# A change to a kernel

A Trainium2 kernel in raw Bass. Each change is traced through the code before it is run; then its result is given, and at the end why.

## The inputs

From the reference program:

~~~python
kernel_name = 'mk_perceiver_d2_seqx_r2_dd84e4'
~~~

The reference program's inputs, by name, type and shape:

~~~text
x: float32 [1, 512, 512]
ctx_1024: float32 [1, 8192, 512]
pos_BxS2: int32 [1, 8192]
mask_Bx1xSxS2_ik1: int32 [1, 1, 512, 8192]
L0_xattn_Wv: float32 [32, 32]
L0_xattn_Wk: float32 [32, 32]
L0_xattn_Wq: float32 [32, 32]
L0_xattn_Wo: float32 [512, 512]
L0_xattn_bo: float32 [512]
L0_attn_in_proj_w: float32 [512, 2048]
L0_attn_conv_w: float32 [1024, 4]
L0_attn_conv_b: float32 [1024]
L0_attn_x_proj_w: float32 [1024, 64]
L0_attn_dt_proj_w: float32 [32, 1024]
L0_attn_dt_proj_b: float32 [1024]
L0_attn_A_log: float32 [1024, 16]
L0_attn_D: float32 [1024]
L0_attn_out_proj_w: float32 [1024, 512]
L0_attn_ln_g: float32 [512]
L0_attn_ln_b: float32 [512]
L0_ffn_gate_w: float32 [8, 512]
L0_ffn_gate_bias: float32 [8]
L0_ffn_Wu: float32 [8, 2048, 512]
L0_ffn_bu: float32 [8, 2048]
L0_ffn_Wd: float32 [8, 512, 2048]
L0_ffn_bd: float32 [8, 512]
L0_ffn_sWu: float32 [2048, 512]
L0_ffn_sbu: float32 [2048]
L0_ffn_sWd: float32 [512, 2048]
L0_ffn_sbd: float32 [512]
L1_xattn_Wq: float32 [512, 512]
L1_xattn_Wk: float32 [512, 512]
L1_xattn_Wv: float32 [512, 512]
L1_xattn_Wo: float32 [512, 512]
L1_xattn_bo: float32 [512]
L1_attn_slope_rate: float32 [8, 1, 1]
L1_attn_qkvu_w: float32 [2048, 512]
L1_attn_qkvu_b: float32 [2048]
L1_attn_out_w: float32 [512, 512]
L1_attn_out_b: float32 [512]
L1_attn_theta: float32 [8, 1, 64]
L1_ffn_w_qkv: float32 [512, 1536]
L1_ffn_w_o: float32 [512, 512]
L1_ffn_g1: float32 [512]
L1_ffn_b1: float32 [512]
L1_ffn_wg: float32 [512, 8]
L1_ffn_w1: float32 [8, 512, 2048]
L1_ffn_bb1: float32 [8, 2048]
L1_ffn_w2: float32 [8, 2048, 512]
L1_ffn_bb2: float32 [8, 512]
L1_ffn_g2: float32 [512]
L1_ffn_b2: float32 [512]
~~~

## The kernel

This version passes the check below. Parts that the changes do not touch are left out, as marked.

~~~python
from contextlib import ExitStack
import concourse.bass as bass
from concourse import mybir
F32 = mybir.dt.float32
F32R = mybir.dt.float32r
BF16 = mybir.dt.bfloat16
F8 = mybir.dt.float8e4
I32 = mybir.dt.int32
ALU = mybir.AluOpType
ACT = mybir.ActivationFunctionType
AXIS_X = mybir.AxisListType.X
P = 128
T = 512
D = 512
S2 = 8192
TT = T // P
DT = D // P
H = 16
DH = D // H
E = 8
FF = 2048
BIG = 2.0 ** 67
NEG_BIG = -BIG
# ... lines 24 to 29 stand in the diff
DIN = 1024
NST = 16
DTR = 32
GT = DIN // P
NH = 4
# ... lines 35 to 37 left out
NU = FF // (FU * P)
class Kernel:
    def __init__(self, nc, ins, out, ctx):
# ... lines 41 to 43 left out
        self.ctx = ctx
        self.live, self.old, self.cleared = [], [], []
        self.ntmp = 0
        self.ident = self.sbuf(ctx, "ident", [P, P], F32)
        self.ident_big = self.sbuf(ctx, "ident_big", [P, P], BF16)
        self.ones = self.sbuf(ctx, "ones", [P, P], F32)
        self.x = self.sbuf(ctx, "x", [P, TT, D], F32)
        self.xnT = self.sbuf(ctx, "xnT", [P, DT, T], F32)
        self.psum = ctx.enter_context(nc.psum_tensor("psum", [P, 8, 512], F32))
    def bank(self, n):
        return self.psum[:, n, :]
    def sbuf(self, ctx, name, shape, dt):
        self.ntmp += 1
        return ctx.enter_context(self.nc.sbuf_tensor(f"{name}_{self.ntmp}", shape, dt))
    def sem(self, name, keep=False):
        self.ntmp += 1
        s = self.nc.alloc_semaphore(name=f"{name}_{self.ntmp}")
        if not keep:
            self.live.append(s)
        return s
    def clear_old(self, e):
        for s in self.old:
            e.sem_clear(s)
        self.cleared, self.old = self.old, []
    def block_over(self):
        for s in self.cleared:
            self.nc.release_semaphore(s)
        self.cleared, self.old, self.live = [], self.live, []
    def dram(self, name, shape):
        return self.nc.dram_tensor(name, shape, F32, kind="Internal").ap()
def matmuls(e, out, terms, start=True, stop=True):
    ins = None
    for n, (lhsT, rhs) in enumerate(terms):
        ins = e.matmul(out, lhsT, rhs, start=start and n == 0, stop=stop and n == len(terms) - 1)
    return ins
# ... lines 79 to 84 left out
        def _(e):
            e.dma_start(k.x[:], k.i["x"].rearrange("o (i p) d -> p (o i) d", p=P)).then_inc(s_x, 16)
            e.wait_ge(s_x, 16)
            k.clear_old(e)
# ... lines 89 to 99 left out
class Norm:
    def __init__(self, k, ctx):
# ... lines 102 to 112 left out
        self.s_xT = k.sem("s_ln_xT")
    def dve_variance(self, v, src):
# ... lines 115 to 121 left out
    def act_root(self, a):
        a.wait_ge(self.s_var, 1)
        a.activation(self.rstd[:], self.rstd[:], ACT.Sqrt).then_inc(self.s_root, 1)
    def dve_rows(self, v, dst, src):
        v.wait_ge(self.s_root, 1)
        v.reciprocal(self.rstd[:], self.rstd[:]).then_inc(self.s_rec, 1)
        v.wait_ge(self.s_rec, 1)
        for i in range(TT):
            v.tensor_scalar(dst[:, i, :], src[:, i, :], self.mv[:, i, 0:1], self.rstd[:, i:i + 1], ALU.subtract,
                            ALU.mult).then_inc(self.s_rows, 1)
# ... lines 132 to 142 left out
    def pe_turn(self, p, src):
# ... lines 144 to 151 left out
    def dve_turned(self, v, dst, gain=None):
# ... lines 153 to 162 left out
def prepare_context(k, mask_k, spare, m4, comb, wq0, wk0, xn, x_rows):
    nc, i = k.nc, k.i
    k.k0 = [k.dram(f"k0_{n}", [D, S2]) for n in ("hi", "lo")]
    k.k1 = [k.dram(f"k1_{n}", [D, S2]) for n in ("hi", "lo")]
    k.v1 = k.dram("v1_heads", [H, P, KT * DH])
    with ExitStack() as ctx:
        wk = [k.sbuf(ctx, f"wk{n}", [P, DT, D], F32R) for n in ("hi", "lo")]
# ... lines 170 to 175 left out
        norm = Norm(k, ctx)
        kept = KeptRows(k, ctx, k.i["L0_xattn_bo"], x_rows)
# ... lines 178 to 183 left out
        s_out = [k.sem("s_k1v1_stored") for _ in range(2)]
# ... lines 185 to 187 left out
        s_small, s_m4, s_m4c = k.sem("s_l0w"), k.sem("s_m4_mm"), k.sem("s_m4_copied")
        s_clear = k.sem("s_m4_clear")
        ctxT = i["ctxT"].rearrange("(k p) n -> p k n", p=P)
        maskT = i["maskT"].rearrange("(k p) q -> p k q", p=P)
        k0 = [t.rearrange("(k p) n -> p k n", p=P) for t in k.k0]
        k1 = [t.rearrange("(k p) n -> p k n", p=P) for t in k.k1]
        v1 = k.v1.rearrange("h p n -> p h n")
        def cols(s):
            return slice(s * CH, (s + 1) * CH)
        with nc.Block() as block:
            @block.sync
            def _(e):
# ... lines 200 to 214 left out
                for s in range(STEPS):
# ... lines 216 to 221 left out
                    for n in range(2):
                        e.dma_start(k0[n][:, :, cols(s)], cx[b][n][:].bitcast(F32)).then_inc(s_k0[b], 16)
                    e.wait_ge(s_klo, DT * (s + 1))
                    for n in range(2):
                        e.dma_start(k1[n][:, :, cols(s)], kst[b][n][:].bitcast(F32)).then_inc(s_out[b], 16)
                    e.wait_ge(s_vcp, VT * (s + 1))
# ... lines 228 to 235 stand in the diff
                    if s == 2:
                        kept.sp_store(e)
                kept.sp_end(e)
                for b in range(2):
                    e.wait_ge(s_k0[b], 32 * (STEPS // 2))
                    e.wait_ge(s_out[b], 48 * (STEPS // 2))
                k.clear_old(e)
            @block.tensor
            def _(e):
                for s in range(STEPS):
# ... lines 246 to 257 left out
                    for t in range(VT):
# ... lines 259 to 262 left out
                        rows = slice(t * P, (t + 1) * P)
                        matmuls(e, k.bank(4 + t), [(cx[b][x][:, c, rows], wv[a][:, c, :]) for c in range(DT)
                                                   for a, x in ((0, 0), (0, 1), (1, 0))]).then_inc(s_vmm, 1)
                    if s == 2:
                        e.wait_ge(s_small, 6 * 16)
# ... lines 268 to 281 stand in the diff
                for n, part in enumerate((wk, wv)):
                    e.wait_ge(s_win[n], 16)
                    e.activation(part[0][:], w_in[n][:].bitcast(F32), ACT.Copy).then_inc(s_whi, 1)
                for s in range(STEPS):
                    b = s % 2
                    for m in range(DT):
# ... lines 288 to 290 left out
                        if s >= 2 and m == 0:
                            e.wait_ge(s_out[b], 48 * (s // 2))
                        e.activation(kst[b][0][:, m, :], k.bank(m), ACT.Copy).then_inc(s_khi, 1)
# ... lines 294 to 300 left out
            def _(e):
# ... lines 302 to 316 left out
                for s in range(STEPS):
# ... lines 318 to 330 left out
                    if s == 2:
                        e.wait_ge(s_m4, 1)
                        e.wait_ge(s_clear, 1)
                        for g in range(4):
                            rows = slice(DH * g, DH * (g + 1))
                            e.tensor_copy(m4[rows, rows], k.bank(7)[rows, rows]).then_inc(s_m4c, 1)
                        norm.dve_turned(e, k.xnT)
        k.block_over()
PAIRS = KT // 2
WAVES = KT // 4
OUT_STEP, OUT_BACK = 18, 42
ROWS_STEP, ROWS_BACK = PAIRS - 3, KT
RECS = 8
REC_STEPS = range(OUT_STEP + 2, OUT_STEP + 2 + RECS)
def wave_step(w):
    return 2 * w + 2
# ... lines 347 to 352 stand in the diff
        self.free_at, self.used = dict.fromkeys(banks, 0), {n: -3 + j for j, n in enumerate(banks)}
        self.user = dict.fromkeys(banks)
        self._take(("rows", 0), 0, 0, first)
        for b in range(H * KT):
            h, t = divmod(b, KT)
            waves = sums.pe_waves(h)
            if t == 2 * OUT_STEP + 2 and h > 0:
                self._take(("out", h - 1), b, KT * h + OUT_BACK)
# ... lines 361 to 369 left out
        self.bank[user], self.user_before[user] = n, self.user[n]
        self.user[n], self.free_at[n], self.used[n] = user, back, b
class Sums:
    def __init__(self, by_dve, waves, by_dma, last_waves, last_by_dma):
        self.by_dve, self.waves, self.last_waves = by_dve, waves, last_waves
        self.dma_tiles, self.last_dma_tiles = by_dma, last_by_dma
        self.dve_adds = max(0, len(by_dve) - 1)
        self.first_two = 0 if by_dve else 1
        self.pool_adds = len(self.by_pool(0)) - self.first_two
# ... lines 379 to 392 left out
class KeptRows:
    def __init__(self, k, ctx, bias, rows):
        self.k, self.bias, self.rows = k, bias, rows
        self.row = k.sbuf(ctx, "out_bias", [P, D], F32)
        self.s_row, self.s_sum, self.s_kept = k.sem("s_out_bias"), k.sem("s_x_biased"), k.sem("s_x_kept")
    def sp_load(self, e):
        e.dma_start(self.row[:], self.bias.partition_broadcast(P)).then_inc(self.s_row, 16)
    def pool(self, e, norm):
        e.wait_ge(self.s_row, 16)
        e.wait_ge(norm.s_rows, TT)
        for i in range(TT):
            e.tensor_tensor(self.k.x[:, i, :], self.k.x[:, i, :], self.row[:], ALU.add).then_inc(self.s_sum, 1)
    def sp_store(self, e):
        e.wait_ge(self.s_sum, TT)
# ... lines 407 to 438 stand in the diff
    n_q, n_p = 3, 7 if masked else 16
    kring = 22 if masked else 36
# ... lines 441 to 443 left out
        sums = Sums([], [9, 10, 11], [2, 5, 8, 11, 14, 17, 24, 27, 30], [9, 10, 11, 12, 13, 14, 15], [2, 5, 8, 11, 14, 17])
    banks = Banks((0, 1, 7), 7, sums)
# ... lines 446 to 465 stand in the diff
    s_score, s_exp, s_wave = k.sem("s_score"), k.sem("s_exp"), k.sem("s_wave")
    s_pre = k.sem("s_mask_first")
# ... lines 468 to 476 left out
    def chunk_cols(c):
        return slice(c * KC, (c + 1) * KC)
# ... lines 479 to 498 left out
    with nc.Block() as block:
        @block.sync
# ... lines 501 to 510 stand in the diff
                rows = slice(h * DH, (h + 1) * DH)
                if n >= kring:
# ... lines 513 to 534 stand in the diff
                if c == 3 and h == H - 1:
                    if masked:
                        e.wait_ge(s_red, H * PAIRS)
                    e.dma_start(wo, w_out).then_inc(s_wo, 16)
            e.wait_ge(s_wave, WAVES * H)
            e.dma_start(k.x[:], x_rows).then_inc(s_xback, 16)
            k.clear_old(e)
        @block.tensor
        def _(e):
            def maxima(q):
                h, r = divmod(q, PAIRS)
                c2, i = divmod(r, TT)
                n = NKC * h + 2 * c2
# ... lines 548 to 557 stand in the diff
                ins.then_inc(s_max, 1)
            def turn_mask(q):
# ... lines 560 to 606 left out
            def sum_wave(h, w):
                first, last = sums.pe_waves(h)[0], sums.pe_waves(h)[-1]
# ... lines 609 to 616 left out
            def head_out(h):
# ... lines 618 to 621 left out
                if sums.pe_waves(h):
                    e.wait_ge(s_pesum, pe_sums(h))
                    e.matmul(out[3 * DH:4 * DH, :], k.ones[:, 0:DH], den_pe, start=True, stop=True)
                e.matmul(out[0:DH, :], comb, o_sb[:], start=True, stop=True)
                e.matmul(out[DH:2 * DH, :], k.ones[:, 0:DH], den_pool[h % 2][:, 0, :], start=True, stop=True)
                e.matmul(out[2 * DH:3 * DH, :], k.ones[:, 0:DH], den_pool[h % 2][:, 1, :], start=True, stop=True
                         ).then_inc(s_head, 1)
            def waves_after(h, p):
                for w in range(WAVES):
                    if h > 0 and wave_step(w) == p + PAIRS:
# ... lines 632 to 652 stand in the diff
                if p == OUT_STEP and h > 0:
                    head_out(h - 1)
            waves_after(H, 0)
            e.wait_ge(s_wo, 16)
            e.wait_ge(s_exp, H * KT)
# ... lines 658 to 667 left out
            for i in range(TT):
                e.wait_ge(s_div, DT + i)
                e.matmul(k.bank(2 + i), attT[:, DT - 1, i * P:(i + 1) * P], wo[:, DT - 1, :], start=False, stop=True
                         ).then_inc(s_proj, 1)
        @block.scalar
        def _(e):
            def m_hi_rows(h):
# ... lines 675 to 680 stand in the diff
                h, p = divmod(g - n_p, PAIRS)
                if p // 2 in sums.pe_waves(h):
# ... lines 683 to 689 left out
            def exponentials(b):
                e.wait_ge(s_score, b + 1)
# ... lines 692 to 695 left out
            def mask_first(b):
                wait_for_bank(e, "block", b)
                e.activation(bank_of("block", b), masks[1][:, b % KT, :], ACT.Copy, scale=BIG).then_inc(s_pre, 1)
            def take_values(h):
# ... lines 700 to 702 left out
                e.activation(o_sb[:], vbank, ACT.Copy).then_inc(s_osb, 1)
            def take_sums(h):
# ... lines 705 to 707 left out
                e.activation(den_pe, bank_of("sums", h), ACT.Copy, scale=1.0 / DH).then_inc(s_pesum, 1)
            def head_rows(h):
                g = slice(DH * (h % 4), DH * (h % 4) + DH)
                e.wait_ge(s_head, h + 1)
                out = bank_of("out", h)
                e.activation(attT[g, h // 4, :], out[0:DH, :], ACT.Copy).then_inc(s_att, 1)
# ... lines 714 to 719 stand in the diff
                    a = turned_banks(q)[0]
                    e.wait_ge(s_maskT, q + 1)
                    e.activation(masks[0][:, i, 2 * c2 * KC:2 * (c2 + 1) * KC],
                                 k.psum[:, a:a + 2, :].rearrange("p b n -> p (b n)"), ACT.Copy).then_inc(s_maskq, 1)
# ... lines 724 to 742 left out
        def _(e):
            def maxima(q):
# ... lines 745 to 769 left out
            def add_tile(h, j):
# ... lines 771 to 773 left out
                if j == 0:
                    if h >= 2:
                        e.wait_ge(s_head, h - 1)
                    e.tensor_tensor(den[:], prob[PAIRS * h % n_p], tile, ALU.add).then_inc(s_ddve, 1)
# ... lines 778 to 780 left out
            def den_sum(h):
                g = slice(DH * (h % 4), DH * (h % 4) + DH)
                e.wait_ge(s_att, 2 * h + 2)
                out = bank_of("out", h)
                if sums.pe_waves(h):
                    e.tensor_tensor(den4[g, :], den4[g, :], out[3 * DH:4 * DH, :], ALU.add).then_inc(s_dhalf, 1)
                    e.wait_ge(s_dhalf, pe_sums(h))
                e.tensor_tensor(den4[g, :], den4[g, :], out[2 * DH:3 * DH, :], ALU.add).then_inc(s_dsum, 1)
# ... lines 789 to 805 stand in the diff
                    m_lo_rows(h + 1)
                if 3 <= p < 3 + sums.dve_adds:
# ... lines 808 to 814 left out
            for i in range(TT):
# ... lines 816 to 818 left out
                e.tensor_tensor(attT[:, DT - 1, cols], attT[:, DT - 1, cols], den4[:, cols], ALU.mult).then_inc(s_div, 1)
# ... lines 820 to 824 left out
        def _(e):
            e.memset(lo_sign[rows_m, :], -1.0).then_inc(s_sign, 1)
# ... lines 827 to 832 stand in the diff
                e.wait_ge(s_dpool, sums.pool_done(h, sums.by_pool(h)[-1]))
                e.wait_ge(s_ddma[h % n_dma], 16 * sums.dma_done(h, sums.by_dma(h)[-1], n_dma))
# ... lines 835 to 844 left out
            def add_by_pool(h, p, tile):
                den, tiles = den_pool[h % 2], sums.by_pool(h)
                e.wait_ge(s_exp, 2 * (PAIRS * h + p) + 2)
                if p == tiles[1] and not sums.by_dve:
                    if h >= 2:
                        e.wait_ge(s_head, h - 1)
                    e.tensor_tensor(den[:], prob[(PAIRS * h + tiles[0]) % n_p], tile, ALU.add).then_inc(s_dpool, 1)
# ... lines 852 to 857 left out
            def divide(g):
                e.wait_ge(s_rec, RECS * (g + 1))
                e.tensor_tensor(attT[:, g, :], attT[:, g, :], den4[:], ALU.mult).then_inc(s_div, 1)
# ... lines 861 to 873 left out
    k.block_over()
def l0_cross(k):
    x_rows = k.dram("x0_kept", [P, TT, D])
    with ExitStack() as outer:
        attT = k.sbuf(outer, "attT", [P, DT, T], F32)
# ... lines 879 to 909 stand in the diff
    x_rows = k.dram("x_kept", [P, TT, D])
    with ExitStack() as outer:
        attT = k.sbuf(outer, "attT", [P, DT, T], F32)
# ... lines 913 to 964 stand in the diff
    PAD = 3
    with ExitStack() as ctx:
        w = k.sbuf(ctx, "in_proj", [P, DT, 2 * DIN], F32)
        w_part = [k.sbuf(ctx, "in_proj_" + n, [P, DT, 2 * DIN], F32R) for n in ("hi", "lo")]
        x_part = [k.sbuf(ctx, "x_" + n, [P, DT, T], F32R) for n in ("hi", "lo")]
        xn = k.sbuf(ctx, "xn", [P, TT, D], F32)
# ... lines 971 to 975 left out
        first, second = Norm(k, ctx), Norm(k, ctx)
# ... lines 977 to 1086 left out
class StepWeights:
    def __init__(self, k, ctx):
        self.xp = k.sbuf(ctx, "x_proj", [P, GT, DTR + 2 * NST], F32)
        self.dtw = k.sbuf(ctx, "dt_proj", [DTR, DIN], F32)
        self.dtb = k.sbuf(ctx, "dt_bias", [P, GT], F32)
        self.dcol = k.sbuf(ctx, "D_col", [P, GT], F32)
        self.a = k.sbuf(ctx, "A", [P, GT, NST], F32)
POOL_C = (2, 6, 10, 14)
def scan_states(k, u, zs, w, s_half):
    nc = k.nc
    rows = DTR + 2 * NST
# ... lines 1098 to 1105 left out
    with ExitStack() as tmp:
# ... lines 1107 to 1119 left out
        s_sum, s_z = k.sem("s_y_sum"), k.sem("s_yz")
# ... lines 1121 to 1132 left out
        with nc.Block() as block:
            @block.sync
            def _(e):
# ... lines 1136 to 1138 left out
                for g in range(per):
                    for n, done in enumerate((s_b, s_c)):
                        at = (n * NST + g * NH) * T
# ... lines 1142 to 1259 left out
def l0_scan(k):
# ... lines 1261 to 1263 left out
    with ExitStack() as outer:
# ... lines 1265 to 1270 left out
        with ExitStack() as ctx:
            w = k.sbuf(ctx, "out_proj", [P, GT - DT, D], F32)
            s_w, s_mm, s_x = k.sem("s_out_w"), k.sem("s_out_mm"), k.sem("s_x_added")
            with nc.Block() as block:
                @block.sync
                def _(e):
                    e.dma_start(w[:], out_w[:, DT:, :]).then_inc(s_w, 16)
                    k.clear_old(e)
# ... lines 1279 to 1287 left out
                def _(e):
                    for i in range(TT):
                        e.wait_ge(s_mm, i + 1)
                        e.tensor_tensor(k.x[:, i, :], k.x[:, i, :], k.bank(i), ALU.add).then_inc(s_x, 1)
# ... lines 1292 to 1294 left out
GRP = 4
# ... lines 1296 to 1310 left out
class Routes:
    def __init__(self, k, ctx):
        self.w01 = [k.sbuf(ctx, f"weight_{n}", [P, TT], F32) for n in range(2)]
        self.slot = [k.sbuf(ctx, f"slot_{n}", [P, TT], F32) for n in range(2)]
        self.slot_i = [k.sbuf(ctx, f"slot_int_{n}", [P, TT], I32) for n in range(2)]
        self.expert_i = k.sbuf(ctx, "spill_expert_int", [P, SPILL], I32)
class Router:
    def __init__(self, k, tmp, routes, w_gate, bias_row, softmax):
        self.k, self.to, self.w_gate, self.bias_row, self.softmax = k, routes, w_gate, bias_row, softmax
        self.s = k.sbuf(tmp, "scores", [P, TT, E], F32)
        self.before = k.sbuf(tmp, "before", [P, E, E], F32)
# ... lines 1322 to 1333 left out
        self.first = k.sbuf(tmp, "spill_first", [P, E], F32)
        self.spread = k.sbuf(tmp, "spread", [P, E, E], F32)
        self.at = k.sbuf(tmp, "slot_of_expert", [P, TT, E], F32)
# ... lines 1337 to 1360 left out
    def pe_logits(self, p):
        for i in range(TT):
            terms = [(self.k.xnT[:, c, i * P:(i + 1) * P], self.w_gate[:, c, :]) for c in range(DT)]
# ... lines 1364 to 1367 left out
    def pe_count(self, p):
        both = self.sel[2]
        p.wait_ge(self.s_sel, 1)
        p.wait_ge(self.s_const, 6)
        for i in range(TT + 1):
            terms = [(self.k.ones[:], both[:, j, :]) for j in range(i)]
# ... lines 1374 to 1377 left out
    def act(self, a):
        if self.softmax:
            a.wait_ge(self.s_step, 2)
            a.activation(self.s[:], self.s[:], ACT.Exp).then_inc(self.s_act, 1)
        else:
            a.wait_ge(self.s_logits, 1)
            a.activation(self.s[:], self.logits(), ACT.Sigmoid).then_inc(self.s_act, 1)
# ... lines 1385 to 1404 left out
        rows = [P, TT, E]
# ... lines 1406 to 1445 left out
        sel, st, n, rows = self.sel, self.s_step, self.steps, [P, TT, E]
# ... lines 1447 to 1503 left out
        self.part = [k.sbuf(tmp, f"up_bias_{n}", [P, P], F32R) for n in ("hi", "lo")]
        self.down_part = [k.sbuf(tmp, f"down_bias_{n}", [E, D], F32R) for n in ("hi", "lo")]
        self.s_mm, self.s_hi, self.s_lo = k.sem("s_bias_mm"), k.sem("s_bias_hi"), k.sem("s_bias_lo")
        self.s_out = k.sem("s_bias_stored")
    def pe(self, e):
        e.transpose(self.k.bank(6)[:, 0:P], self.cols[:], self.k.ident[:]).then_inc(self.s_mm, 1)
    def act(self, e):
        e.activation(self.down_part[0][:], self.down_b, ACT.Copy).then_inc(self.s_hi, 1)
        e.wait_ge(self.s_mm, 1)
        e.activation(self.part[0][:], self.k.bank(6)[:, 0:P], ACT.Copy).then_inc(self.s_hi, 1)
    def dve(self, e):
        e.wait_ge(self.s_hi, 1)
        e.tensor_tensor(self.down_part[1][:], self.down_b, self.down_part[0][:].bitcast(F32), ALU.subtract
                        ).then_inc(self.s_lo, 1)
        e.wait_ge(self.s_hi, 2)
        e.tensor_tensor(self.part[1][:], self.k.bank(6)[:, 0:P], self.part[0][:].bitcast(F32), ALU.subtract
                        ).then_inc(self.s_lo, 1)
    def sp(self, e):
        e.wait_ge(self.s_lo, 2)
        for n in range(2):
            e.dma_start(self.up[n].rearrange("e (m p) -> (e m) p", p=P), self.part[n][:].bitcast(F32)
                        ).then_inc(self.s_out, 16)
            e.dma_start(self.down[n], self.down_part[n][:].bitcast(F32)).then_inc(self.s_out, 16)
        e.wait_ge(self.s_out, 64)
class Rows:
    def __init__(self, k, src, part):
        self.src, self.part = src, part
        self.s_hi, self.s_lo = k.sem("s_rows_hi"), k.sem("s_rows_lo")
    def act(self, e):
        for i in range(TT):
            e.activation(self.part[0][:, i, :], self.src[:, i, :], ACT.Copy).then_inc(self.s_hi, 1)
    def dve(self, e):
        for i in range(TT):
            e.wait_ge(self.s_hi, i + 1)
            e.tensor_tensor(self.part[1][:, i, :], self.src[:, i, :], self.part[0][:, i, :].bitcast(F32), ALU.subtract
                            ).then_inc(self.s_lo, 1)
class ExpertWeights:
    def __init__(self, k, ctx, loaded, split, raw=()):
        self.loaded, self.split = loaded, split
        self.raw = [*raw] + [k.sbuf(ctx, "weight_raw", [P, FU, D], F32) for _ in range(RAW - len(raw))]
        self.hi = [k.sbuf(ctx, "weight_hi", [P, FU, D], F32R) for _ in range(RING)]
        self.lo = [k.sbuf(ctx, "weight_lo", [P, FU, D], F32R) for _ in range(RING)]
# ... lines 1546 to 1549 left out
    def act(self, e, q):
        e.wait_ge(self.s_raw[q % RAW], 16 * (q // RAW + 1))
        e.activation(self.hi[q % RING][:], self.raw[q % RAW][:], ACT.Copy).then_inc(self.s_whi, 1)
    def dve(self, e, q):
        e.wait_ge(self.s_whi, q + 1)
        e.tensor_tensor(self.lo[q % RING][:], self.raw[q % RAW][:], self.hi[q % RING][:].bitcast(F32), ALU.subtract
                        ).then_inc(self.s_wlo, 1)
# ... lines 1557 to 1564 left out
    def pool(self, e):
        for t in self.up_b + self.down_b + [self.ones2]:
            e.memset(t[:].bitcast(F32), 0.0).then_inc(self.s_zero, 1)
        e.wait_ge(self.s_zero, 5)
        e.memset(self.ones2[0:2, :].bitcast(F32), 1.0).then_inc(self.s_one, 1)
# ... lines 1570 to 1576 left out
    def sp_first(self, e, bias):
        e.wait_ge(self.s_zero, 5)
        for s in range(2):
            self.load_up(e, bias, s, slice(0, 1))
        self.load_down(e, bias, 0, slice(0, 1))
class SlotRows:
    def __init__(self, k, ctx, rows, route, early, first, spare):
        self.k, self.rows, self.route, self.early, self.spare = k, rows, route, early, spare
# ... lines 1585 to 1591 left out
    def bank(self, g, n):
        if g > 0:
            return self.k.bank(6 + n % 2)
        return self.k.bank((6, 7, 4, 5, 6, 7, 4, 5)[n] if self.early else (6 + n) % 8)
    def pool(self, e):
        e.iota(self.slot_no, [[1, GRP * P]], base=0, channel_multiplier=0, allow_small_or_imprecise_dtypes=True
               ).then_inc(self.s_no, 1)
# ... lines 1599 to 1603 left out
        at = TT * g + i
# ... lines 1605 to 1614 left out
        c, part = divmod(n, 2)
        at = 2 * DT * g + n
# ... lines 1617 to 1624 left out
    def act(self, e, g, c):
        e.wait_ge(self.s_gat, 2 * DT * g + 2 * c + 1)
        e.activation(self.xg[g % 2][0][:, c, :], self.bank(g, 2 * c), ACT.Copy).then_inc(self.s_xhi, 1)
    def dve(self, e, g, c):
        e.wait_ge(self.s_gat, 2 * DT * g + 2 * c + 2)
        e.tensor_copy(self.xg[g % 2][1][:, c, :], self.bank(g, 2 * c + 1)).then_inc(self.s_xlo, 1)
# ... lines 1631 to 1639 left out
    hi, lo, s_wlo = weights.hi, weights.lo, weights.s_wlo
# ... lines 1641 to 1866 left out
        self.acc, self.func, self.scale = acc, func, scale
# ... lines 1868 to 1870 left out
        self.part = [[[tiles.hi[2 * b + n], tiles.lo[2 * b + n]] for n in range(2)] for b in range(2)]
# ... lines 1872 to 1879 left out
    def pool(self, e, s_read):
        e.tensor_scalar(self.down_b, self.down_b, self.scale, None, ALU.mult).then_inc(self.s_part, 1)
        e.wait_ge(self.s_part, 1)
        e.wait_ge(s_read, TT)
        for i in range(TT):
            e.tensor_tensor(self.acc[:, i, :], self.acc[:, i, :], self.down_b, ALU.add).then_inc(self.s_bias, 1)
    def sp(self, e):
        for u in range(NU):
            for n, src in enumerate((self.up_w, self.down_w)):
                if u >= 2:
                    e.wait_ge(self.s_wlo, 2 * (u - 2) + n + 1)
                e.dma_start(self.raw[u % 2][n][:], src[u]).then_inc(self.s_raw[u % 2][n], 16)
# ... lines 1892 to 1976 left out
        xn = k.sbuf(outer, "xn", [P, TT, D], F32)
# ... lines 1978 to 1981 left out
        rows = Rows(k, xn, x_part)
        first = [k.sbuf(outer, f"x_then_slot_x_{n}", [P, DT, T], F32R)[:] for n in ("hi", "lo")]
# ... lines 1984 to 2115 left out
        block = k.sbuf(ctx, "head_blocks", [P, P], F32)
# ... lines 2117 to 2119 left out
        part = k.sbuf(ctx, "kv_sums", [P, 3, 2, P], F32)
        state = [k.sbuf(ctx, "state", [P, 2, TT, P], F32) for _ in range(2)]
        rs = k.sbuf(ctx, "rs", [P, TT], F32)
        xn = k.sbuf(ctx, "xn_then_gated", [P, TT, D], F32)
        gated, sq = xn, turns
        norm = Norm(k, ctx)
# ... lines 2126 to 2416 left out
        part = [k.sbuf(tmp, n, [P, DT, T], F32R) for n in ("part_hi", "part_lo")]
        norm = Norm(k, tmp)
        s_w, s_causal, s_stack = k.sem("s_ffnw"), k.sem("s_causal"), k.sem("s_stack")
        s_qkmm, s_qkcp, s_vmm, s_vcp = k.sem("s_qk_mm"), k.sem("s_qk_copied"), k.sem("s_v_mm"), k.sem("s_v_copied")
        s_hi, s_lo = k.sem("s_part_hi"), k.sem("s_part_lo")
# ... lines 2422 to 2436 left out
            def _(e):
                e.memset(causal[:], 0.0).then_inc(s_causal, 1)
                e.wait_ge(s_causal, 1)
                e.affine_select(out=causal[:], in_=causal[:], compare_op=ALU.is_ge, fill=NEG_BIG, base=(TT - 1) * P,
                                pattern=[[-1, (TT - 1) * P + T]], channel_multiplier=1)
# ... lines 2442 to 2487 left out
    s_score, s_top, s_exp, s_div = k.sem("s_score"), k.sem("s_top"), k.sem("s_exp"), k.sem("s_divided")
    s_turn, s_tdve, s_tact = k.sem("s_turned"), k.sem("s_probT_dve"), k.sem("s_probT_act")
    s_val, s_att = k.sem("s_values"), k.sem("s_att")
    scale = DH ** -0.5
# ... lines 2492 to 2497 left out
        def _(e):
            k.clear_old(e)
# ... lines 2500 to 2591 left out
        wo = k.sbuf(outer, "w_o", [P, DT, D], F32)
        xn = k.sbuf(outer, "xn", [P, TT, D], F32)
        gw = k.sbuf(outer, "gate_w", [P, DT, E], F32)
        cols = k.sbuf(outer, "up_b", [P, P], F32)
        s_wo, s_small = k.sem("s_ffn_wo", keep=True), k.sem("s_ffn_small", keep=True)
# ... lines 2597 to 2608 left out
        rows = Rows(k, hh, x_part)
# ... lines 2610 to 2617 left out
                def _(e):
                    bias.sp(e)
                    biases.sp_first(e, bias)
                    k.clear_old(e)
                @block.gpsimd
                def _(e):
                    biases.pool(e)
                    route.pool(e)
                    e.wait_ge(norm.s_rows, TT)
                    slots.pool(e)
# ... lines 2628 to 2677 left out
        s_out = [k.sem("s_out") for _ in range(TT)]
        with nc.Block() as block:
            @block.vector
            def _(e):
                last.dve_variance(e, hh)
                last.dve_rows_gained(e, k.x, hh, gain2[:], lambda m: k.x[:, m, :])
            @block.scalar
            def _(e):
                last.act_root(e)
# ... lines 2687 to 2715 left out
    ctx = a["ctx_1024"][0]
# ... lines 2717 to 2733 left out
    d["L1_xattn_WqT3"] = np.tile(a["L1_xattn_Wq"].T.reshape(D, H, 1, DH), (1, 1, 3, 1)).reshape(D, H * QROWS)
# ... lines 2735 to 2764 left out
~~~

## The check

Each version is built for the chip and then run in the instruction-level simulator with its race detector on. The run must end, and the outputs must be finite and agree with the reference within bounds. A version can fail by a data race, a semaphore race, a deadlock, NaN or inf, wrong values, a read of memory that it has not written, or a refusal by the build. The simulator fills memory that was never written with NaN and refuses most reads of bytes that still belong to an earlier tile.

## Change 1, to the kernel above

~~~diff
--- before.py
+++ after.py
@@ -24,6 +24,7 @@
 KC = 512
 NKC = S2 // KC
 LEAD = 4
+FIRST_LEAD = 2
 KT = S2 // P
 QROWS = 3 * DH
 NCH = H * NKC
@@ -228,8 +229,8 @@
                     e.dma_start(v1[:, :, s * VT * DH:(s + 1) * VT * DH], vst[b][:].rearrange("p h t d -> p h (t d)")
                                 ).then_inc(s_out[b], 16)
                     if s == 0:
-                        e.dma_start(wq0[:], i["L0_xattn_Wq"]).then_inc(s_small, 16)
-                        e.dma_start(wk0[:], i["L0_xattn_Wk"]).then_inc(s_small, 16)
+                        e.dma_start(wq0, i["L0_xattn_Wq"]).then_inc(s_small, 16)
+                        e.dma_start(wk0, i["L0_xattn_Wk"]).then_inc(s_small, 16)
                         for g in range(4):
                             e.dma_start(comb[g * DH:(g + 1) * DH, :], i["L0_xattn_WvT"]).then_inc(s_small, 16)
                         kept.sp_load(e)
@@ -268,14 +269,14 @@
                         e.wait_ge(s_vcp, VT * (s + 1))
                         for g in range(4):
                             rows = slice(DH * g, DH * (g + 1))
-                            ins = e.matmul(k.bank(7)[rows, rows], wq0[:], wk0[:], start=True, stop=True)
+                            ins = e.matmul(k.bank(7)[rows, rows], wq0, wk0, start=True, stop=True)
                         ins.then_inc(s_m4, 1)
                         e.wait_ge(s_klo, DT * (s + 1))
                         norm.pe_turn(e, xn)
                         e.wait_ge(norm.s_xT, DT)
             @block.gpsimd
             def _(e):
-                e.memset(m4[:], 0.0).then_inc(s_clear, 1)
+                e.memset(m4, 0.0).then_inc(s_clear, 1)
                 kept.pool(e, norm)
             @block.scalar
             def _(e):
@@ -347,6 +348,11 @@
 def waves_done(g):
     h, p = divmod(g, PAIRS)
     return WAVES * h + p // 2 + 1
+def maxima_at(g):
+    late = LEAD - FIRST_LEAD
+    if g < late:
+        return [PAIRS + FIRST_LEAD + 2 * g + n for n in range(2)]
+    return [g + PAIRS + LEAD]
 class Banks:
     def __init__(self, banks, first, sums):
         self.bank, self.user_before = {}, {}
@@ -407,32 +413,112 @@
         e.dma_start(self.rows, self.k.x[:]).then_inc(self.s_kept, 16)
     def sp_end(self, e):
         e.wait_ge(self.s_kept, 16)
-class Queries:
-    def __init__(self, k, ctx):
-        self.k = k
+class MixedQueries:
+    banks, needed, parts = (2, 3, 4, 5), {0: 2, 1: 4}, range(0, 4)
+    def __init__(self, k, prob, mix):
+        self.k, self.mix = k, mix
         self.dram = [k.dram(f"q_{n}_{k.ntmp}", [D, T]) for n in ("hi", "lo")]
-        self.part = [k.sbuf(ctx, f"q_{n}", [P, DT, T], F32R) for n in ("hi", "lo")]
+        at = self.parts.start
+        self.part = [prob[:, at + 2 * n:at + 2 * n + 2, :, :].rearrange("p n a t -> p (n a) t").bitcast(F32R) for n in range(2)]
         self.s_mm, self.s_hi, self.s_lo = k.sem("s_q_mm"), k.sem("s_q_hi"), k.sem("s_q_lo")
         self.s_out = k.sem("s_q_stored")
-    def pe(self, e, terms):
+    first_k = 3
+    def sp_first(self, e, load_k):
+        for n in range(self.first_k):
+            load_k(n)
+    def sp_rest(self, e):
+        pass
+    def sp_head(self, e, h, q_stack, s_q):
+        if h == 0:
+            e.wait_ge(self.s_lo, 1)
+        rows = slice(h * DH, (h + 1) * DH)
+        for g, part in enumerate((0, 1, 0)):
+            e.dma_start(q_stack[g * DH:(g + 1) * DH, :].bitcast(F32), self.part[part][rows, 0, :].bitcast(F32)).then_inc(s_q, 16)
+    def sp_store(self, e):
+        e.wait_ge(self.s_lo, DT)
+        for n in range(2):
+            e.dma_start(self.dram[n].rearrange("(c p) t -> p c t", p=P), self.part[n].bitcast(F32)).then_inc(self.s_out, 16)
+    def pe_chunk(self, e, c):
+        e.matmul(self.k.bank(self.banks[c]), self.mix, self.k.xnT[:, c, :], start=True, stop=True).then_inc(self.s_mm, 1)
+    def pe_first(self, e):
         for c in range(DT):
-            matmuls(e, self.k.bank(2 + c), terms(c)).then_inc(self.s_mm, 1)
+            self.pe_chunk(e, c)
+    def pe_between(self, e, q):
+        pass
     def act(self, e):
         for c in range(DT):
             e.wait_ge(self.s_mm, c + 1)
-            e.activation(self.part[0][:, c, :], self.k.bank(2 + c), ACT.Copy).then_inc(self.s_hi, 1)
-    def dve(self, e):
+            e.activation(self.part[0][:, c, :], self.k.bank(self.banks[c]), ACT.Copy).then_inc(self.s_hi, 1)
+    def dve_chunk(self, e, c):
+        e.wait_ge(self.s_hi, c + 1)
+        e.tensor_tensor(self.part[1][:, c, :], self.k.bank(self.banks[c]), self.part[0][:, c, :].bitcast(F32), ALU.subtract
+                        ).then_inc(self.s_lo, 1)
+    def dve_first(self, e):
         for c in range(DT):
-            e.wait_ge(self.s_hi, c + 1)
-            e.tensor_tensor(self.part[1][:, c, :], self.k.bank(2 + c), self.part[0][:, c, :].bitcast(F32), ALU.subtract
-                            ).then_inc(self.s_lo, 1)
-    def sp(self, e):
-        for n, done in enumerate((self.s_hi, self.s_lo)):
-            e.wait_ge(done, DT)
-            e.dma_start(self.dram[n].rearrange("(c p) t -> p c t", p=P), self.part[n][:].bitcast(F32)
-                        ).then_inc(self.s_out, 16)
-        e.wait_ge(self.s_out, 32)
-def cross_attention(k, ctx, q_hi_lo, k_hi_lo, v_heads, wo, w_out, x_rows, comb, scale, masks, attT):
+            self.dve_chunk(e, c)
+    def dve_between(self, e, q):
+        pass
+    def pool(self, e):
+        pass
+class ProjectedQueries(MixedQueries):
+    banks, needed, parts = (6, 7, 0, 1), {}, range(10, 14)
+    first_k = 8
+    def __init__(self, k, ctx, prob, comb, x_rows):
+        super().__init__(k, prob, None)
+        self.comb = comb
+        self.wq3 = prob[:, 0:6, :, :].rearrange("p n a t -> p (n a t)").rearrange("p (c h n) -> p c h n", c=DT, n=QROWS)
+        self.wq = prob[:, 6:8, :, :].rearrange("p n a t -> p (n a) t")
+        self.xn = prob[:, 8:10, :, :].rearrange("p n a t -> p (n a) t")
+        self.norm = Norm(k, ctx)
+        self.kept = KeptRows(k, ctx, k.i["L1_xattn_bo"], x_rows)
+        self.s_wq3, self.s_wq, self.s_comb = k.sem("s_wq3"), k.sem("s_wq"), k.sem("s_comb")
+    def sp_first(self, e, load_k):
+        e.dma_start(self.wq3, self.k.i["L1_xattn_WqT3"].rearrange("(k p) (h n) -> p k h n", p=P, n=QROWS)
+                    ).then_inc(self.s_wq3, 16)
+        self.kept.sp_load(e)
+        for n in range(self.first_k):
+            load_k(n)
+    def sp_rest(self, e):
+        self.kept.sp_store(e)
+        self.kept.sp_end(e)
+    def pe_piece(self, e, c, d):
+        ins = e.matmul(self.k.bank(self.banks[c]), self.wq[:, d, c * P:(c + 1) * P], self.k.xnT[:, d, :], start=d == 0,
+                       stop=d == DT - 1)
+        if d == DT - 1:
+            ins.then_inc(self.s_mm, 1)
+    def pe_first(self, e):
+        self.norm.pe_turn(e, self.xn)
+        e.wait_ge(self.s_wq, DT)
+        e.wait_ge(self.norm.s_xT, DT)
+        for c in range(2):
+            for d in range(DT):
+                self.pe_piece(e, c, d)
+    def pe_between(self, e, q):
+        if q < 2 * DT:
+            self.pe_piece(e, 2 + q // DT, q % DT)
+    def act(self, e):
+        self.norm.act_root(e)
+        e.wait_ge(self.s_wq3, 16)
+        for c in range(DT):
+            e.activation(self.wq[:, c, :].rearrange("p (h n) -> p h n", n=DH), self.wq3[:, c, :, 0:DH], ACT.Copy
+                         ).then_inc(self.s_wq, 1)
+        super().act(e)
+    def dve_first(self, e):
+        for g in range(4):
+            rows = slice(g * DH, (g + 1) * DH)
+            e.tensor_copy(self.comb[rows, :], self.k.ident[rows, rows]).then_inc(self.s_comb, 1)
+        self.norm.dve_variance(e, self.k.x)
+        self.norm.dve_rows(e, self.xn, self.k.x)
+        self.norm.dve_turned(e, self.k.xnT)
+        for c in range(2):
+            self.dve_chunk(e, c)
+    def dve_between(self, e, q):
+        if q in (5, 9):
+            self.dve_chunk(e, 2 + (q - 5) // 4)
+    def pool(self, e):
+        self.kept.pool(e, self.norm)
+        e.wait_ge(self.kept.s_sum, TT)
+def cross_attention(k, ctx, lead, prob_all, den4, k_hi_lo, v_heads, wo, w_out, x_rows, comb, scale, masks, attT):
     nc = k.nc
     masked = masks is not None
     rows_m = slice(QROWS, QROWS + 2)
@@ -446,20 +532,20 @@
     q_stack = [k.sbuf(ctx, "q_stack", [QROWS + 2, T], F32R) for _ in range(n_q)]
     k_ring = k.sbuf(ctx, "k_ring", [QROWS + 2, kring, KC], F32R)
     v_buf = [k.x[:, j, :] for j in range(4)]
-    prob = [k.sbuf(ctx, "prob", [P, 2, T], F32)[:] for _ in range(n_p - 2)] + [k.xnT[:, 0:2, :], k.xnT[:, 2:4, :]]
+    prob = [prob_all[:, n, :, :] for n in range(n_p - 2)] + [k.xnT[:, 0:2, :], k.xnT[:, 2:4, :]]
     row_max = k.sbuf(ctx, "row_max", [P, TT, NKC // 2], F32)
     top2 = k.sbuf(ctx, "row_top2", [P, TT, 2], F32)
     den_pool = [k.sbuf(ctx, "den_pool", [P, 2, T], F32) for _ in range(2)]
     n_dma, merge_step = (1, 1) if masked else (2, 3)
     den_dma = [k.sbuf(ctx, "den_dma", [P, 2, T], F32) for _ in range(n_dma)]
     den_pe = prob[(PAIRS * (H - 1) + 24) % n_p][:, 0, :] if not sums.waves else k.sbuf(ctx, "den_pe", [P, T], F32)[:]
-    den4 = k.sbuf(ctx, "den_of_4_heads", [P, T], F32)
     lo_sign = k.sbuf(ctx, "lo_sign", [QROWS + 2, 1], F32)
     o_sb = k.sbuf(ctx, "o_sb", [P, T], F32)
-    s_k = [k.sem("s_k") for _ in range(kring)]
+    s_k = [k.sem("s_k") for _ in range(kring // 2)]
     s_v = [k.sem("s_v") for _ in range(4)]
     s_q = [k.sem("s_q") for _ in range(n_q)]
     s_wo, s_xback = k.sem("s_wo"), k.sem("s_x_back")
+    s_warm = k.sem("s_exp_ready")
     s_sign, s_ring = k.sem("s_lo_sign"), k.sem("s_ring_init")
     s_max, s_red = k.sem("s_max_mm"), k.sem("s_max_reduced")
     s_top, s_topT, s_mhi, s_mlo = k.sem("s_top"), k.sem("s_top_turned"), k.sem("s_m_hi"), k.sem("s_m_lo")
@@ -501,10 +587,9 @@
         def _(e):
             def load_q(h):
                 rows = slice(h * DH, (h + 1) * DH)
-                if h >= n_q:
-                    e.wait_ge(s_score, KT * (h - n_q + 1))
+                e.wait_ge(s_score, KT * (h - n_q + 1))
                 for g, part in enumerate((0, 1, 0)):
-                    e.dma_start(q_stack[h % n_q][g * DH:(g + 1) * DH, :].bitcast(F32), q_hi_lo[part][rows, :]
+                    e.dma_start(q_stack[h % n_q][g * DH:(g + 1) * DH, :].bitcast(F32), lead.dram[part][rows, :]
                                 ).then_inc(s_q[h % n_q], 16)
             def load_k(n):
                 h, c = divmod(n, NKC)
@@ -513,22 +598,29 @@
                     e.wait_ge(s_score, 4 * (n - kring) + 4)
                 for g, part in enumerate((0, 0, 1)):
                     e.dma_start(k_ring[g * DH:(g + 1) * DH, n % kring, :].bitcast(F32),
-                                k_hi_lo[part][rows, chunk_cols(c)]).then_inc(s_k[n % kring], 16)
+                                k_hi_lo[part][rows, chunk_cols(c)]).then_inc(s_k[n % kring // 2], 16)
             def load_v(m):
                 if m >= 4:
                     e.wait_ge(s_wave, WAVES * (m - 4) // 4 + WAVES // 4)
                 e.dma_start(v_buf[m % 4], v_heads[m // 4][:, m % 4 * T:(m % 4 + 1) * T]).then_inc(s_v[m % 4], 16)
-            load_q(0)
-            for n in range(kring):
+            lead.sp_first(e, load_k)
+            for h in range(n_q):
+                lead.sp_head(e, h, q_stack[h], s_q[h])
+            first = lead.first_k
+            for n in range(first, min(kring, first + 8)):
                 load_k(n)
-            load_q(1)
+            lead.sp_store(e)
+            for n in range(first + 8, kring):
+                load_k(n)
+            lead.sp_rest(e)
             for m in range(4):
                 load_v(m)
+            e.wait_ge(lead.s_out, 32)
             for n in range(NCH):
                 h, c = divmod(n, NKC)
                 if n + kring < NCH:
                     load_k(n + kring)
-                if c == 1 and h + 2 < H:
+                if c == 1 and n_q <= h + 2 < H:
                     load_q(h + 2)
                 if c % 4 == 1 and 4 <= 4 * h + c // 4 + 3 < 4 * H:
                     load_v(4 * h + c // 4 + 3)
@@ -548,10 +640,11 @@
                 if r == 0:
                     e.wait_ge(s_q[h % n_q], 48 * (h // n_q + 1))
                 if i == 0:
-                    e.wait_ge(s_k[n % kring], 48 * (n // kring + 1))
-                    e.wait_ge(s_k[(n + 1) % kring], 48 * ((n + 1) // kring + 1))
+                    e.wait_ge(s_k[n % kring // 2], 96 * (n // kring + 1))
                 if q >= 2:
                     e.wait_ge(s_red, q - 1)
+                if q in lead.needed:
+                    e.wait_ge(lead.s_lo, lead.needed[q])
                 for a in range(2):
                     ins = e.matmul(max_banks(q)[:, a * KC:(a + 1) * KC], q_stack[h % n_q][0:QROWS, i * P:(i + 1) * P],
                                    k_ring[0:QROWS, (n + a) % kring, :], start=True, stop=True)
@@ -632,21 +725,26 @@
                         wave(h - 1, w)
                     elif h < H and wave_step(w) == p:
                         wave(h, w)
+            lead.pe_first(e)
             if masked:
                 turn_mask(0)
                 turn_mask(1)
-            for q in range(PAIRS + LEAD):
+            for q in range(PAIRS + FIRST_LEAD):
                 if q == PAIRS + 1:
                     max_rows(0)
                 maxima(q)
+                lead.pe_between(e, q)
                 if masked and q + 2 < PAIRS:
                     turn_mask(q + 2)
             for g in range(H * PAIRS):
                 h, p = divmod(g, PAIRS)
                 scores(2 * g)
-                if g + PAIRS + LEAD < H * PAIRS:
-                    maxima(g + PAIRS + LEAD)
+                first, *second = maxima_at(g)
+                if first < H * PAIRS:
+                    maxima(first)
                 scores(2 * g + 1)
+                for q in second:
+                    maxima(q)
                 waves_after(h, p)
                 if p == ROWS_STEP and h + 1 < H:
                     max_rows(h + 1)
@@ -675,6 +773,10 @@
                 e.wait_ge(s_topT, h + 1)
                 e.activation(q_stack[h % n_q][rows_m, :], bank_of("rows", h)[rows_m, :], ACT.Copy).then_inc(s_mhi, 1)
             def tile_free(g):
+                if g in lead.parts:
+                    e.wait_ge(lead.s_out, 32)
+                    for n in range(n_q):
+                        e.wait_ge(s_q[n], 48)
                 if g < n_p:
                     return
                 e.wait_ge(s_wave, waves_done(g - n_p))
@@ -714,6 +816,8 @@
                 if h % 4 == 0 and h > 0:
                     e.wait_ge(s_div, h // 4)
                 e.activation(den4[g, :], out[DH:2 * DH, :], ACT.Copy).then_inc(s_att, 1)
+            lead.act(e)
+            e.activation(den4[0:1, 0:1], k.ones[0:1, 0:1], ACT.Exp).then_inc(s_warm, 1)
             if masked:
                 for q in range(PAIRS):
                     c2, i = divmod(q, TT)
@@ -789,17 +893,20 @@
             def reciprocal(g, cols):
                 e.wait_ge(s_dsum, 4 * (g + 1))
                 e.reciprocal(den4[:, cols], den4[:, cols]).then_inc(s_rec, 1)
+            lead.dve_first(e)
             e.wait_ge(s_sign, 2)
-            for q in range(PAIRS + LEAD):
+            for q in range(PAIRS + FIRST_LEAD):
                 if q == PAIRS + 1:
                     m_lo_rows(0)
                 maxima(q)
+                lead.dve_between(e, q)
                 if q == PAIRS - 1:
                     top_of_rows(0)
             for g in range(H * PAIRS):
                 h, p = divmod(g, PAIRS)
-                if g + PAIRS + LEAD < H * PAIRS:
-                    maxima(g + PAIRS + LEAD)
+                for q in maxima_at(g):
+                    if q < H * PAIRS:
+                        maxima(q)
                 if p == LAST_SUM and h + 1 < H:
                     top_of_rows(h + 1)
                 if p == PAIRS - 2 and h + 1 < H:
@@ -827,6 +934,9 @@
             e.wait_ge(s_sign, 1)
             e.memset(lo_sign[QROWS:QROWS + 1, :], 0.0).then_inc(s_sign, 1)
             for n in range(kring):
+                if n == 12:
+                    e.wait_ge(s_ring, n)
+                    lead.pool(e)
                 e.memset(k_ring[rows_m, n, :].bitcast(F32), -1.0).then_inc(s_ring, 1)
             e.wait_ge(s_ring, kring)
             def merge(h):
@@ -879,31 +989,16 @@
         with ExitStack() as ctx:
             mask_k = k.sbuf(ctx, "mask_k", [P, KT, T], F8)
             comb = k.sbuf(ctx, "comb", [P, DH], F32)
+            den4 = k.sbuf(ctx, "den_of_4_heads", [P, T], F32)
+            m4, wq, wk = den4[:, 0:P], den4[0:DH, P:P + DH], den4[0:DH, P + DH:P + 2 * DH]
             with ExitStack() as tmp:
                 spare = k.sbuf(tmp, "spare", [P, DT, D], F32)
-                m4 = k.sbuf(tmp, "m4", [P, P], F32)
-                wq = k.sbuf(tmp, "wq", [DH, DH], F32)
-                wk = k.sbuf(tmp, "wk", [DH, DH], F32)
                 prepare_context(k, mask_k, spare, m4, comb, wq, wk, attT, x_rows)
-                q = Queries(k, tmp)
-                with k.nc.Block() as block:
-                    @block.sync
-                    def _(e):
-                        q.sp(e)
-                        k.clear_old(e)
-                    @block.tensor
-                    def _(e):
-                        q.pe(e, lambda c: [(m4[:], k.xnT[:, c, :])])
-                    @block.scalar
-                    def _(e):
-                        q.act(e)
-                    @block.vector
-                    def _(e):
-                        q.dve(e)
-                k.block_over()
             mask_q = k.sbuf(ctx, "mask_q", [P, TT, S2], BF16)
+            prob = k.sbuf(ctx, "prob", [P, 5, 2, T], F32)
+            lead = MixedQueries(k, prob, m4)
             wo = mask_q[:, 0, 0:2 * DT * D].bitcast(F32).rearrange("p (c n) -> p c n", c=DT)
-            cross_attention(k, ctx, q.dram, k.k0, k.i["ctx_heads"], wo,
+            cross_attention(k, ctx, lead, prob, den4, k.k0, k.i["ctx_heads"], wo,
                             k.i["L0_xattn_WoT"].rearrange("(k p) n -> p k n", p=P),
                             x_rows, comb[:], D ** -0.5, (mask_q, mask_k), attT)
 def l1_cross(k):
@@ -913,52 +1008,10 @@
         wo = k.sbuf(outer, "w_out", [P, DT, D], F32)
         with ExitStack() as ctx:
             comb = k.sbuf(ctx, "comb", [P, DH], F32)
-            with ExitStack() as tmp:
-                wq3 = k.sbuf(tmp, "wq3", [P, DT, H, QROWS], F32)
-                wq = k.sbuf(tmp, "wq", [P, DT, D], F32)
-                xn = k.sbuf(tmp, "xn", [P, TT, D], F32)
-                norm = Norm(k, tmp)
-                q = Queries(k, tmp)
-                s_wq3, s_wq = k.sem("s_wq3"), k.sem("s_wq")
-                kept = KeptRows(k, tmp, k.i["L1_xattn_bo"], x_rows)
-                with k.nc.Block() as block:
-                    @block.sync
-                    def _(e):
-                        e.dma_start(wq3[:], k.i["L1_xattn_WqT3"].rearrange("(k p) (h n) -> p k h n", p=P, n=QROWS)
-                                    ).then_inc(s_wq3, 16)
-                        kept.sp_load(e)
-                        kept.sp_store(e)
-                        q.sp(e)
-                        kept.sp_end(e)
-                        k.clear_old(e)
-                    @block.gpsimd
-                    def _(e):
-                        kept.pool(e, norm)
-                    @block.vector
-                    def _(e):
-                        for g in range(4):
-                            rows = slice(g * DH, (g + 1) * DH)
-                            e.tensor_copy(comb[rows, :], k.ident[rows, rows])
-                        norm.dve_variance(e, k.x)
-                        norm.dve_rows(e, xn, k.x)
-                        norm.dve_turned(e, k.xnT)
-                        q.dve(e)
-                    @block.scalar
-                    def _(e):
-                        norm.act_root(e)
-                        e.wait_ge(s_wq3, 16)
-                        for c in range(DT):
-                            e.activation(wq[:, c, :].rearrange("p (h n) -> p h n", n=DH), wq3[:, c, :, 0:DH], ACT.Copy
-                                         ).then_inc(s_wq, 1)
-                        q.act(e)
-                    @block.tensor
-                    def _(e):
-                        norm.pe_turn(e, xn)
-                        e.wait_ge(s_wq, DT)
-                        e.wait_ge(norm.s_xT, DT)
-                        q.pe(e, lambda c: [(wq[:, d, c * P:(c + 1) * P], k.xnT[:, d, :]) for d in range(DT)])
-                k.block_over()
-            cross_attention(k, ctx, q.dram, k.k1, k.v1, wo[:], k.i["L1_xattn_WoT"].rearrange("(k p) n -> p k n", p=P),
+            den4 = k.sbuf(ctx, "den_of_4_heads", [P, T], F32)
+            prob = k.sbuf(ctx, "prob", [P, 14, 2, T], F32)
+            lead = ProjectedQueries(k, ctx, prob, comb, x_rows)
+            cross_attention(k, ctx, lead, prob, den4, k.k1, k.v1, wo[:], k.i["L1_xattn_WoT"].rearrange("(k p) n -> p k n", p=P),
                             x_rows, comb[:], DH ** -0.5, None, attT)
 def scan_inputs(k, u, zs, w_steps):
     nc = k.nc
~~~

### Trace

1. Hunks, in order.
- `FIRST_LEAD = 2` and `maxima_at` reorder the early maxima.
- `m4`, `wq0`, `wk0` become views of `den4`, columns 0:128, 128:160, 160:192.
- `Queries` becomes `MixedQueries` (banks 2-5, prob slots 0-3) and `ProjectedQueries` (banks 6, 7, 0, 1; `wq3` slots 0-5, `wq` 6-7, `xn` 8-9, parts 10-13).
- `prob` comes from `prob_all`; `s_k` is halved; `s_warm` is new.
- SP: heads 0-2 load from SBUF; the k loads are reordered; a wait on `s_out` is added.
- PE: paired `s_k` wait, `lead.needed`, `pe_first`, `pe_between`.
- ACT: `tile_free` waits, `lead.act`, a warm-up `Exp` into `den4[0:1, 0:1]`.
- DVE and Pool get lead hooks; both separate query blocks go away.

2. Constants: KT = 64, PAIRS = 32, NKC = 16, DH = 32, QROWS = 96.

3. `maxima_at`: late = 2. The prologue runs q = 0..33. g = 0 gives [34, 35], g = 1 gives [36, 37], g = 2 gives [38], g = 475 gives [511]. Each q appears once, ascending, on PE and DVE alike. PE `maxima(35)` needs `s_red` 34, which DVE gives in its prologue. The `s_max`/`s_red` counts match.

4. Paired `s_k`: n = 16h + 2·c2 is even and kring (22, 36) is even, so n and n+1 share one semaphore: six DMAs, 96. Masked n = 22 uses `s_k[0]` and waits 192. Its load waits `s_score >= 4`, which follows `maxima(0)` and its wait for 96 on PE. No mixed count arises.

5. `sp_head`: rows h·32 for h < 3 lie in chunk 0; `s_lo >= 1` covers lo, and hi through `dve_chunk`'s `s_hi` wait. `load_q` starts at head 3, after `wait_ge(lead.s_out, 32)`, and `s_q[0]` reaches 96. Sound.

6. Shapes: a part is 2 slots × 2 × 512 = [P, 4, 512]. `wq3` is 6 × 1024 = 6144 = 4·16·96. The part views are `.bitcast(F32R)` of an F32 tensor written by ACT and DVE; the Trainium skill does not say whether the build accepts that. ACT reads its PSUM bank before DVE does (`s_hi`), and other chunks sit in other banks. The SBUF total cannot be formed: the parts and `wq3` moved into existing slots, `m4` into `den4`, and only a `Norm` and a 2 KiB bias row join layer 1.

7. Masked banks. `pe_first` writes banks 2-5, then `turn_mask(0)`, `turn_mask(1)`, then maxima guarded by `needed` {0: 2, 1: 4}, which matches maxima in banks (2,3) and (4,5). The body of `turn_mask` and `turned_banks` is left out.

8. Does the warm-up write race the reads of `m4`? The line is `e.activation(den4[0:1, 0:1], k.ones[0:1, 0:1], ACT.Exp)`, and `den4[0, 0]` is `m4[0, 0]`, the stationary operand of all four `pe_chunk` matmuls. It follows `lead.act`, whose last trip waits `s_mm >= 4`, incremented on the fourth matmul itself. That wait precedes the warm-up on the ACT queue, so all reads of `m4` are complete. The next write of that element is `head_rows(0)` on ACT with g = 0:32. No `wait_ge(s_warm, …)` is printed. The ACT queue is strict FIFO, and `head_rows(0)` waits `s_head >= 1`, which depends through PE on `s_exp` of later ACT instructions. The write is overwritten before `den_sum` reads it; the residual question is only how a same-engine write-after-write is judged, and the chain through later completions covers it.

9. Prob slots, masked. ACT first writes slots 0-3 at g = 0..3, all in `lead.parts`: `s_out >= 32` and `s_q[n] >= 48` cover `sp_store` and all three `sp_head` reads. Both values are reached exactly before any further increment, because `load_q(3)` waits `s_score >= 64`. Slots 5-6 are `xnT`, read by `pe_chunk` before any score on PE, with matmuls in program order. Guarded.

10. Prob slots, unmasked. Slots 0-5 (`wq3`) are read by ACT copies whose `s_wq` PE awaits before any score. Slots 6-7 (`wq`) and 14-15 (`xnT`) are read by `pe_piece` up to q = 7, before the scores. Slots 8-9 (`xn`) are read by `pe_turn`. Slots 10-13 carry the `tile_free` waits. Each exponential waits `s_score`, so these close.

11. Unmasked PSUM. `pe_turn` banks are left out; PE waits `norm.s_xT >= 4` before chunks 0-1 in banks 6, 7 and before the maxima, so the turn banks are drained. Chunks 2-3 accumulate in banks 0, 1, interleaved with maxima in other banks; the Trainium skill, "PSUM — Partial Sum Buffer", states that `first_mm` clears only its own bank, so the groups survive provided `max_banks` avoids 0 and 1 (left out, 2-5 by step 7). Bank 7 is next written by `max_rows(0)` at q = 33; `maxima(2)` already waited `s_red >= 1`, issued by DVE after `dve_chunk(1)`, which read bank 7. Bank 6 closes likewise for chunk 0. Banks 0, 1 are read by DVE after maxima 5 and 9, and PE waits `s_red >= 32` before the scores. Closed by later DVE completions.

12. Deadlock, unmasked. DVE `dve_chunk(2)` at q = 5 needs `s_hi >= 3`, hence PE piece q = 3, which needs only `s_red >= 2`. `dve_chunk(3)` at q = 9 needs piece q = 7, needing `s_red >= 6`, given before chunk 2. SP: `sp_head(0)` waits `s_lo >= 1`, fed by `wq3`, issued first. `sp_store` waits `s_lo >= 4`, needing maxima up to q = 9: chunks 0-5, loaded among the first 8. `maxima(0)` needs `s_q[0]`, issued before. No cycle.

13. Deadlock, masked. Loads 0-2 precede `sp_head`, 3-10 follow; `s_lo >= 4` depends only on `pe_first`, ACT and DVE lead code, first on each queue. `maxima(4)` needs chunks 2, 3, both issued. Free.

14. `k.x` is reused as `v_buf`. Unmasked: `sp_rest` stores x after `s_sum >= 4` and waits `s_kept >= 16` before `load_v(0)`. Pool's add waits `norm.s_rows >= 4`, so the DVE reads of x are finished. Masked: the store ended in `prepare_context`. Pool at n = 12 waits `s_ring >= 12`, its own memsets, then runs the adds, which depend only on SP's bias load and DVE; `s_sign >= 2` is given earlier. The ring memsets touch partitions 96:98, the DMAs 0:96.

15. `comb`, unmasked, was behind a block end; it is now written first on DVE, with `s_comb` incremented and no wait printed. `head_out` reads it after PE has waited on `s_xT` and `s_red`, increments from later DVE instructions on a FIFO queue. Ordered by that chain.

16. Removed blocks took a `clear_old`; the attention block still calls it on SP, clearing the previous block's semaphores. `Norm` and `KeptRows` semaphores are allocated before the block and stay live. The masked first-use reads of `m4` and `xnT` follow the end of `prepare_context`.

17. Weighing. No printed line shows a certain fault. The open points are the banks of `turn_mask(0)` and `(1)` against banks 2-5, the F32R views of an F32 tensor at build, and the unwaited `s_warm`. The riskiest new access is the warm-up write over `m4[0, 0]`, closed by `e.wait_ge(self.s_mm, c + 1)` at c = 3. The forecast is a pass, with a data race the likeliest alternative.

Verdict before the run: it passes the check (chance of passing: 66 in 100).

### Result

The version passed the check. It also gave the right result on a Trainium2 chip.

## Why change 1 passed

A near version failed with a data race:

~~~text
RaceCondition: Serialization hazard (Pool instruction with Q7 core 0 writing SBUF partitions 96-111 then Pool instruction with Q7 core 6 writing SBUF partitions 96-111): the earlier instruction is Pool instruction #632 and engine Pool is only synchronized with Pool instructions through #619 when the current instruction issues; two Q7 cores both reading, or both writing, the same 16 SBUF partitions at the same time can corrupt data and hang the Pool engine (seen on trn2 hardware). Make the Pool engine wait for the earlier instruction's completion before it issues the current one.
Earlier instruction:
[cut]
~~~

From that version to this one:

~~~diff
--- before.py
+++ after.py
@@ -518,4 +518,5 @@
     def pool(self, e):
         self.kept.pool(e, self.norm)
+        e.wait_ge(self.kept.s_sum, TT)
 def cross_attention(k, ctx, lead, prob_all, den4, k_hi_lo, v_heads, wo, w_out, x_rows, comb, scale, masks, attT):
     nc = k.nc
@@ -935,4 +936,5 @@
             for n in range(kring):
                 if n == 12:
+                    e.wait_ge(s_ring, n)
                     lead.pool(e)
                 e.memset(k_ring[rows_m, n, :].bitcast(F32), -1.0).then_inc(s_ring, 1)
~~~

The weak place was the Pool queue. `lead.pool(e)` puts the `tensor_tensor` adds on `k.x` (all 128 partitions) between the memsets of `k_ring[rows_m, n, :]`, and `rows_m` is partitions 96:98.

The message states the rule: two Q7 cores both writing the same 16 SBUF partitions at once can corrupt data and hang Pool, so Pool must wait for the earlier instruction's completion. It names core 0 first, then core 6, on partitions 96-111. The message is cut after `Earlier instruction:`, so neither instruction is printed. Likely the earlier one, #632, is a ring memset starting at partition 96 and the later one is a full-width add.

`e.wait_ge(s_ring, n)` at n = 12 makes memsets 0-11 complete before the first add. `e.wait_ge(self.kept.s_sum, TT)` makes the four adds complete before memset 12. No run shown here has only one of the two waits.

The Trainium skill, "GPSIMD Engine Reference", says consecutive Pool instructions are no barrier between cores. On trn2 this has been seen to corrupt data and hang the engine, as the message says; the near version was not run on a chip.

Before the change, `kept.pool` ran in a separate block, which ended before the ring memsets began.

The trace in hindsight. The pass was forecast, but the riskiest access was misnamed: step 17 chose the warm-up write over `m4[0, 0]`, while the near version failed on Pool. Step 14 quoted `s_ring >= 12` only in passing and did not mention the `s_sum` wait after the adds.



Steps 7 and 11 inferred bank numbers from left-out lines; steps 3, 11 and 12 assumed one `s_red` increment per DVE `maxima`. The run settles the F32R views at build, the `turn_mask` banks and the unwaited `s_warm`.

To carry over. When a change interleaves Pool instructions that cover different partition ranges, such as a full-width add among memsets at partitions 96:98, check for a completion wait on both sides of the insertion, even when the tensors differ.
